# A change to a kernel

A Trainium2 kernel in raw Bass. Each change is traced through the code before it is run; then its result is given, and at the end why.

## The inputs

From the reference program:

~~~python
kernel_name = 'mk_xattn_seq_d2_seqx_r8_f318a0'
~~~

The reference program's inputs, by name, type and shape:

~~~text
x: float32 [64, 64, 128]
ctx_1024: float32 [64, 64, 128]
mask_BxS2_ik0: int32 [64, 64]
L0_xattn_w_qkv: float32 [128, 384]
L0_xattn_b_qkv: float32 [384]
L0_xattn_w_ckv: float32 [128, 256]
L0_xattn_b_ckv: float32 [256]
L0_xattn_g1: float32 [128]
L0_xattn_be1: float32 [128]
L0_xattn_g2: float32 [128]
L0_xattn_be2: float32 [128]
L0_xattn_gf: float32 [128]
L0_xattn_bf: float32 [128]
L0_xattn_w1: float32 [128, 512]
L0_xattn_b1: float32 [512]
L0_xattn_w2: float32 [512, 128]
L0_xattn_b2: float32 [128]
L1_xattn_ln_w: float32 [128]
L1_xattn_ln_b: float32 [128]
L1_xattn_wq: float32 [128, 128]
L1_xattn_bq: float32 [128]
L1_xattn_wk: float32 [128, 128]
L1_xattn_bk: float32 [128]
L1_xattn_wv: float32 [128, 128]
L1_xattn_bv: float32 [128]
L1_xattn_wo: float32 [128, 128]
L1_xattn_bo: float32 [128]
~~~

## The kernel

This version passes the check below. Parts that the changes do not touch are left out, as marked.

~~~python
from collections import namedtuple
from contextlib import ExitStack
import concourse.bass as bass
from concourse import mybir
ALU = mybir.AluOpType
ACT = mybir.ActivationFunctionType
AX_X = mybir.AxisListType.X
F32 = mybir.dt.float32
F16 = mybir.dt.float16
BF16 = mybir.dt.bfloat16
I32 = mybir.dt.int32
P = 128
B, T, D = 64, 64, 128
H, DH, F = 16, 8, 512
CB = 8
CHUNKS = B // CB
TOK = CB * T
TILES = TOK // P
FC = F // P
G = 4
HG = H // G
PARTS = 2
TERMS = 3
ROWS = TERMS * HG * DH
Q_PART = (0, 0, 1)
K_PART = (0, 1, 0)
PAIRS = H // 2
VW = 16
# ... lines 29 to 31 left out
CAUSAL = -1e30
N_VEC = 12 + FC
KEYMASK = 32768.0
FILL = 16 * TERMS * G
# ... lines 36 to 42 stand in the diff
def chunk(stage, i):
    return i.base - LAG[stage] + (0 if i.reg is None else i.reg)
def odd(stage, i):
    return (i.base - LAG[stage]) % 2
def runs(stage, i):
    return i.reg is not None or 0 <= i.base - LAG[stage] < CHUNKS
def unit_stage(t):
    return "ffn" if t < 5 else "out" if t < 9 else "in"
def layer(t):
    return 1 if 5 <= t < 9 else 0
# ... lines 53 to 74 stand in the diff
    ("x_t", 2, "a", "in", 0, "act"), ("k0", 2, "b", "in", 0, "dve"),
# ... lines 76 to 85 stand in the diff
READER = {name: who for name, _, _, _, _, who in JOB_LIST}
# ... lines 87 to 93 stand in the diff
POOLED = [("keep", "ffn"), ("mask_row", "ffn"), ("gain", "ffn"), ("offset", "ffn"), ("x1_b2", "ffn"),
# ... lines 95 to 105 stand in the diff
        t = name[1]
        return (runs(unit_stage(t), i) or (b, t) in STARTS) and ahead(i, t, 1) is not None
    return runs(stage, i)
def nth(events, i, name, who=None):
    names = [e[0] for e in events]
    def upto(b):
        whole = sum(happens(n, s, a) for a in range(FIRST, b) for n, s in events if who in (None, READER.get(n)))
        part = [e for e in events[:names.index(name) + 1] if who in (None, READER.get(e[0]))]
        return whole + sum(happens(n, s, b) for n, s in part if b >= FIRST)
    n = upto(i.base)
    if i.reg is None:
        return n
    period = len([e for e in events if who in (None, READER.get(e[0]))])
    assert n > 0 and upto(i.base + 1) - n == period
    return i.reg * period + n
def wait(engine, semaphore, value):
    if not isinstance(value, int) or value > 0:
        engine.wait_ge(semaphore, value)
# ... lines 124 to 129 left out
C_ID, C_HH = 0, P
CW = P + HG
C_IDB, C_EQ, C_HK, C_HQ = 0, P, 2 * P, 2 * P + T
CWB = C_HQ + 2 * T
C_S0 = 0
C_S1 = PAIRS * P
CWS = 2 * PAIRS * P
# ... lines 137 to 154 left out
def xattn_program(nc, io, consts, out):
    ctx = ExitStack()
    with ctx:
        def sb(name, shape, dt=F32):
            return ctx.enter_context(nc.sbuf_tensor(name, shape, dt))
        def two(name, shape, dt=F32):
            return [sb(f"{name}{n}", shape, dt) for n in (0, 1)]
        def sem(name):
            return ctx.enter_context(nc.semaphore(name))
        w_qkv = sb("w_qkv", [P, 3 * D])
        w_ckv = sb("w_ckv", [P, 2 * D])
        w1 = sb("w1", [P, F])
        w2 = sb("w2", [P, FC, D])
        w_t = sb("w_t", [P, 4, D])
        vectors = sb("vectors", [N_VEC, P])
        cols = sb("cols", [P, N_VEC])
        (G1, BE1, GF, BF, LW, LB, BQ0, BK0, BKC, BQ1, BK1, BV1) = range(12)
        B1 = 12
        row_g2 = sb("row_g2", [P, D])
        row_be2 = sb("row_be2", [P, D])
        row_b2 = sb("row_b2", [P, D])
        row_bv0 = sb("row_bv0", [P, D])
        row_bo = sb("row_bo", [P, D])
        half = sb("half", [P, TILES])
        cst = sb("cst", [P, CW + CWB])
        cstb = sb("cstb", [P, CWB], BF16)
        spread = sb("spread", [P, CWS], BF16)
        identity = cst[:, C_ID:C_ID + P]
        hh_mask = cst[:, C_HH:C_HH + HG]
# ... lines 184 to 191 left out
        normed_ft = sb("normed_ft", [P, TOK])
        ctx_t = two("ctx_t", [P, TOK])
        q_part = sb("q_part", [P, PARTS, TOK], F16)
        q_diag = sb("q_diag", [P, PARTS, CB, HG, T], F16)
        k_part = sb("k_part", [P, PARTS, CB, 2, T], F16)
        k1_part = sb("k1_part", [P, PARTS, TOK], F16)
        q_stack = two("q_stack", [P, G, CB, HG * T], F16)
        k_stack = two("k_stack", [P, G, CB, 2 * T], F16)
        q1_stack = sb("q1_stack", [P, G, CB, HG * T], F16)
        k1_stack = sb("k1_stack", [P, G, TOK], F16)
        v0 = two("v0", [P, CB, H, VW])
        v1 = sb("v1", [P, TILES, H, 2, VW])
        probs = two("probs", [P, H, T])
        top = sb("top", [P, 2, PAIRS])
        top_rep = two("top_rep", [P, TOPS], BF16)
        top_row = two("top_row", [P, P], BF16)
# ... lines 208 to 213 left out
        o_nat = sb("o_nat", [P, 2, D])
        x1 = two("x1", [P, TILES, D])
        x2 = two("x2", [P, TILES, D])
        hidden = sb("hidden", [P, FC, TOK])
        k1_full = sb("k1_full", [P, TOK])
# ... lines 219 to 225 stand in the diff
        bank = [ctx.enter_context(nc.psum_tensor(f"bank{n}", [P, 512], F32)) for n in range(8)]
# ... lines 227 to 232 stand in the diff
        s_cast = sem("s_cast")
# ... lines 234 to 239 stand in the diff
        s_job = sem("s_job")
        s_act_job = sem("s_act_job")
        s_dve_job = sem("s_dve_job")
        s_hi = sem("s_hi")
        s_diag = sem("s_diag")
        s_k1_lo = sem("s_k1_lo")
        s_kst = sem("s_kst")
        s_qst = sem("s_qst")
        s_k1st = sem("s_k1st")
        s_q1st = sem("s_q1st")
        s_pool = sem("s_pool")
        s_scores_q = sem("s_scores_q")
        s_top = sem("s_top")
        s_scores_k = sem("s_scores_k")
        s_probs = sem("s_probs")
        s_mixed = sem("s_mixed")
        s_o_t = sem("s_o_t")
        s_side = sem("s_side")
        s_side_read = sem("s_side_read")
        s_x1 = sem("s_x1")
        s_stored = sem("s_stored")
        s_step = sem("s_step")
        tokens = lambda a: a.rearrange("(c t b) q d -> c (b q) t d", c=CHUNKS, b=2)
        x_d, ctx_d, out_d = tokens(io["x"]), tokens(io["ctx_1024"]), tokens(out)
        mask_d = io["mask_BxS2_ik0"].rearrange("(c b) k -> c (b k)", c=CHUNKS)
        block = ctx.enter_context(nc.Block())
        def across(v):
            return v.partition_broadcast(P)
        col_of = [("L0_xattn_g1", 0), ("L0_xattn_be1", 0), ("L0_xattn_gf", 0), ("L0_xattn_bf", 0),
# ... lines 269 to 288 stand in the diff
            with engine.Fori(0, CHUNKS - 3, 2) as r:
                body(Body(r, 1))
                body(Body(r, 2))
            body(Body(None, CHUNKS - 1))
# ... lines 293 to 300 stand in the diff
            def body(i):
                diag = q_diag[:].rearrange("p a b h q -> p a b (h q)")
                if runs("in", i):
                    c = chunk("in", i)
                    wait(sp, s_x1, nth(RESIDUALS, after(i, -1), 5))
                    sp.dma_start(x_in[odd("in", i)][:], x_d[c]).then_inc(s_x, 16)
                    if i.base != FIRST:
# ... lines 308 to 330 stand in the diff
                    sp.dma_start(out_d[chunk("out", i)], result[:]).then_inc(s_stored, 16)
            pipeline(sp, body)
            sp.wait_ge(s_stored, 16 * CHUNKS)
        @block.gpsimd
        def _(pool):
            fills = [(half[:], -0.5), (v0[0][:], 0.0), (v0[1][:], 0.0), (top_row[0][:], 0.0), (top_row[1][:], 0.0),
                     (top_rep[0][:], 0.0), (top_rep[1][:], 0.0)]
# ... lines 338 to 361 stand in the diff
                    nc.gpsimd.tensor_tensor(normed_f[:], normed_f[:], rows(row_be2), ALU.add).then_inc(s_pool, 1)
                    root(i, "x1_again")
                    nc.gpsimd.tensor_tensor(x1[o][:], x1[o][:], rows(row_b2), ALU.add).then_inc(s_pool, 1)
# ... lines 365 to 374 stand in the diff
        def _(act):
            def job(i, name):
                wait(act, s_job, nth(JOBS, i, name))
                return dense_bank[BANK[name]]
            def exp(i, t):
                wait(act, s_scores_k, nth(UNITS, i, t))
# ... lines 381 to 385 left out
            def copy_mixed(i, t):
                wait(act, s_mixed, nth(UNITS, i, t))
                if t % 2:
                    wait(act, s_side, nth(SIDES, i, ("nat", t)))
                half_of = (t + 1) % 2
                if layer(t) == 0:
                    dst = o_t[:, :, half_of, :].rearrange("p (s a) q -> p a s q", s=2)
                    src = mixed[:, 0:256].rearrange("p (a s q) -> p a s q", a=2, s=2)
                else:
                    dst = o_t[:, :, half_of, :]
                    src = mixed[:, 0:256].rearrange("p (g q) -> p g q", g=G)
                nc.scalar.copy(dst, src).then_inc(s_o_t, 1)
            def mix(i, t):
                wait(act, s_side, nth(SIDES, i, ("back", t)))
                if i.base > 0:
                    wait(act, s_job, nth(JOBS, after(i, -1), "out"))
                at = 2 * P * BACK.index(t)
                nc.scalar.activation(
                    mix_t[:, at:at + 2 * P].rearrange("p (t s q) -> p s t q", t=2, s=2),
                    side[:, 0:2 * P].rearrange("p (s t q) -> p s t q", s=2, t=2), ACT.Identity,
                    bias=cols[:, BV1:BV1 + 1]).then_inc(s_side_read, 1)
            def high(i, name, dst, src, bias):
                nc.scalar.activation(dst, src, ACT.Identity, bias=cols[:, bias:bias + 1]).then_inc(s_hi, 1)
            def keys(name, i):
                return job(i, name)[:].rearrange("p (b k) -> p b k", k=T)
            def scaled(i, name, dst, gain, offset):
                nc.scalar.activation(dst[:], job(i, name)[:], ACT.Identity, scale=cols[:, gain:gain + 1],
                                     bias=cols[:, offset:offset + 1]).then_inc(s_act_job, 1)
            def dense(i, t, where):
                if (t, where) == (0, "a") and runs("out", i):
                    wait(act, s_diag, nth(DIAGS, after(i, -1), "q0"))
                    high(i, "q1", q_part[:, 0], job(i, "q1")[:], BQ1)
                if (t, where) == (1, "a") and runs("in", i):
                    nc.scalar.copy(ctx_t[odd("in", i)][:], job(i, "ctx_t")[:]).then_inc(s_act_job, 1)
                if (t, where) == (1, "b") and runs("in", i):
                    if i.base > FIRST:
                        wait(act, s_kst, FILL * chunk("in", i))
# ... lines 423 to 425 left out
                if (t, where) == (2, "b") and runs("in", i):
                    high(i, "k0", k_part[:, 0, :, 0, :], keys("k0", i), BK0)
                if (t, where) == (3, "a") and runs("in", i):
                    wait(act, s_diag, nth(DIAGS, i, "q1"))
# ... lines 430 to 447 stand in the diff
                        ins = nc.scalar.copy(v1[r, :, :, s, 0:DH], src[r])
                    ins.then_inc(s_act_job, 1)
                if (t, where) == (11, "b") and runs("ffn", i):
                    scaled(i, "x2_t", normed_ft, LW, LB)
            def body(i):
                for t in range(SLOTS):
                    unit = runs(unit_stage(t), i)
                    if unit:
                        exp(i, t)
                    if t in BACK and runs("out", i):
                        mix(i, t)
                    dense(i, t, "a")
# ... lines 460 to 481 stand in the diff
                    who = READER[other]
                    wait(pe, s_act_job if who == "act" else s_dve_job, nth(JOBS, before, other, who))
                return dense_bank[BANK[name]]
            def transposes(i, name, src):
# ... lines 486 to 489 left out
            def product(i, name, w, src):
                b = open_job(i, name)
                nc.tensor.matmul(b[:], w, src[:], start=True, stop=True).then_inc(s_job, 1)
# ... lines 493 to 498 left out
            def dense(i, t, where):
                o = odd("in", i)
                if (t, where) == (0, "a") and runs("out", i):
                    wait(pe, s_act_job, nth(JOBS, after(i, -1), "x2_t", "act"))
                    product(i, "q1", w_t[:, 0, :], normed_ft)
                if (t, where) == (1, "a") and runs("in", i):
                    pe.wait_ge(s_ctx, 16 * (chunk("in", i) + 1))
                    transposes(i, "ctx_t", ctx_in)
                if (t, where) == (1, "b") and runs("in", i):
                    wait(pe, s_act_job, nth(JOBS, i, "ctx_t", "act"))
# ... lines 509 to 512 left out
                if (t, where) == (2, "b") and runs("in", i):
                    wait(pe, s_act_job, nth(JOBS, i, "x_t", "act"))
# ... lines 515 to 517 left out
                if t in (4, 5) and where == "a" and runs("in", i):
                    name = ("v0a", "v0b")[t - 4]
                    b = open_job(i, name)
                    for n in range(4):
                        at = slice((4 * (t - 4) + n) * T, (4 * (t - 4) + n + 1) * T)
                        nc.tensor.matmul(b[0:T, n * D:(n + 1) * D], normed_t[:, at], w_qkv[:, 2 * D:3 * D],
                                         start=True, stop=True)
                        ins = nc.tensor.matmul(b[T:P, n * D:(n + 1) * D], ctx_t[o][:, at], w_ckv[:, D:2 * D],
                                               start=True, stop=True)
                    ins.then_inc(s_job, 1)
# ... lines 528 to 547 stand in the diff
                    transposes(i, "x2_t", normed_f)
                if (t, where) == (11, "c") and runs("out", i):
                    wait(pe, s_side_read, nth(SIDES, i, ("back", 10)))
                    by_tokens(i, "out", mix_t, w_t[:, 3, :])
            def by_query(i, t):
                c, b, o = chunk(unit_stage(t), i), place(t), odd(unit_stage(t), i)
# ... lines 554 to 561 stand in the diff
                            hide_key.unsqueeze(1).broadcast_to([P, 4, T]), start=True, stop=False,
                            skip_group_check=True)
                        for a in range(4):
                            g, half_of = 2 * n + a // 2, a % 2
# ... lines 566 to 570 left out
                    else:
                        s = 2 * b + n
                        for a in range(PAIRS):
                            ins = nc.tensor.matmul(
                                query_bank[n][:, a * T:(a + 1) * T],
# ... lines 576 to 582 stand in the diff
                    for m in (0, 1):
                        if layer(t) == 0:
                            nc.tensor.matmul(key_bank[n][:, 256 * m:256 * m + 256], k_stack[o][0:ROWS, 2 * n + m, b, :],
                                             q_stack[o][0:ROWS, 2 * n + m, b, :], start=(m == 0), stop=False,
# ... lines 587 to 595 left out
                wait(pe, s_side_read, nth(SIDES, j, ("top", slot)))
# ... lines 597 to 602 left out
            def top_to_rows(i, t, slot):
                wait(pe, s_top, nth(UNITS, i, t))
                wait(pe, s_side_read, nth(SIDES, slot[0], ("top", slot[1])) - 1)
                nc.tensor.transpose(side_rows, top_rep[t % 2][:], identity_b).then_inc(s_side, 1)
            def to_tokens(i, t):
                wait(pe, s_o_t, nth(UNITS, i, t) - 1 if runs(unit_stage(t), i) else nth(UNITS, i, t))
                wait(pe, s_side_read, nth(SIDES, i, ("nat", t)) - 1)
# ... lines 610 to 613 left out
            def to_features(i, t):
                wait(pe, s_side_read, nth(SIDES, i, ("back", t)) - 1)
# ... lines 616 to 618 left out
            def values(i, t):
                wait(pe, s_probs, nth(UNITS, i, t))
                wait(pe, s_o_t, nth(UNITS, i, t) - 1)
# ... lines 622 to 629 left out
                else:
                    for h in range(H):
                        j, g = h % 4, h // 4
                        ins = nc.tensor.matmul(
                            mixed[32 * j:32 * j + 32, T * g:T * g + T],
                            v1[:, b, h].rearrange("p s w -> p (s w)"), pr[:, h, :], start=True, stop=True)
                ins.then_inc(s_mixed, 1)
# ... lines 637 to 659 stand in the diff
            steps = [0]
            def step(ins):
# ... lines 662 to 673 stand in the diff
            def flat(a):
                return a[:].rearrange("p t d -> p (t d)")
            def norm_stats(i, name, src):
                for t in range(TILES):
                    ins = nc.vector.bn_stats(stat6[:, t, :], src[:, t, :])
# ... lines 679 to 684 left out
            def norm_rows(i, name, src, dst):
                wait(dve, s_rstd, nth(NORMS, i, name))
                for t in range(TILES):
                    ins = nc.vector.tensor_scalar(dst[:, t, :], src[:, t, :], mean_var[name][:, t, 0:1],
                                                  rstd[name][:, t:t + 1], ALU.subtract, ALU.mult)
                ins.then_inc(s_norm, 1)
            def low(i, name, src, bias, hi, lo):
# ... lines 692 to 714 stand in the diff
            def copy_rows(i, t, slot):
                wait(dve, s_side, nth(SIDES, slot[0], ("top", slot[1])))
                nc.vector.tensor_copy(top_row[t % 2][0:TOPS], side_rows).then_inc(s_side_read, 1)
            def normalize(i, t):
                wait(dve, s_side, nth(SIDES, i, ("nat", t)))
                if layer(t - 1) == 0:
# ... lines 721 to 725 left out
                    for s in (0, 1):
                        num = nat[:, s].rearrange("p (a w) -> p a w", w=32)[:, :, VW * s:VW * s + DH]
                        ins = nc.vector.tensor_tensor(
# ... lines 729 to 731 left out
                    wait(dve, s_side_read, nth(SIDES, i, ("nat", t)))
                    nc.vector.tensor_tensor(x1[o][:, tile, :], x_in[o][:, tile, :], o_nat[:, 0, :],
                                            ALU.add).then_inc(s_x1, 1)
                else:
# ... lines 736 to 738 left out
                    for s in (0, 1):
                        ins = nc.vector.tensor_tensor(
                            o_nat[:, s, :].rearrange("p (h d) -> p h d", d=DH), nat[:, :, s, 0:DH],
                            both[:, :, s].unsqueeze(2).broadcast_to([P, H, DH]), ALU.mult)
                    ins.then_inc(s_side_read, 1)
            def dense(i, t, where):
                o, f = odd("in", i), odd("ffn", i)
# ... lines 746 to 752 stand in the diff
                if (t, where) == (1, "b") and runs("in", i):
                    low(i, "k_ctx", job(i, "k_ctx")[:].rearrange("p (b k) -> p b k", k=T), BKC,
                        k_part[:, 0, :, 1, :], k_part[:, 1, :, 1, :])
                    if i.base > FIRST:
                        wait(dve, s_job, nth(JOBS, after(i, -1), "out"))
                    norm_rows(i, "x", x_in[o], normed)
                if (t, where) == (2, "b") and runs("in", i):
                    low(i, "k0", job(i, "k0")[:].rearrange("p (b k) -> p b k", k=T), BK0, k_part[:, 0, :, 0, :],
                        k_part[:, 1, :, 0, :])
                if (t, where) == (3, "a") and runs("in", i):
                    low(i, "q0", job(i, "q0")[:], BQ0, q_part[:, 0], q_part[:, 1])
                    if i.base > 0:
# ... lines 765 to 771 stand in the diff
                        v0[o][:, b:b + 4, :, 0:DH], job(i, name)[:].rearrange("p (b h d) -> p b h d", b=4, d=DH),
                        row_bv0[:].rearrange("p (h d) -> p h d", d=DH).unsqueeze(1).broadcast_to([P, 4, H, DH]),
                        ALU.add).then_inc(s_dve_job, 1)
# ... lines 775 to 777 left out
                if (t, where) == (5, "b") and runs("ffn", i):
                    if i.base > 0:
                        wait(dve, s_job, nth(JOBS, after(i, -1), "out"))
                    norm_rows(i, "x1", x1[f], normed_f)
                if (t, where) == (6, "b") and runs("ffn", i):
                    wait(dve, s_pool, nth(POOLED, i, "offset"))
# ... lines 784 to 801 stand in the diff
                    nc.vector.tensor_tensor(k1_part[:, 1], k1_full[:], k1_part[:, 0], ALU.subtract).then_inc(s_k1_lo, 1)
                if (t, where) == (11, "c") and runs("out", i):
                    wait(dve, s_pool, nth(POOLED, after(i, -1), "x2_bo"))
                    if i.base > 1 or i.reg is not None:
                        wait(dve, s_stored, 16 * chunk("out", i))
                    nc.vector.tensor_tensor(flat(result), job(i, "out")[:], flat(x2[odd("out", i)]),
                                            ALU.add).then_inc(s_dve_job, 1)
            def body(i):
# ... lines 810 to 829 stand in the diff
        "L0_xattn_b1", "L0_xattn_w2", "L0_xattn_b2", "L1_xattn_ln_w", "L1_xattn_ln_b", "L1_xattn_wq", "L1_xattn_bq",
        "L1_xattn_wk", "L1_xattn_bk", "L1_xattn_wv", "L1_xattn_bv", "L1_xattn_wo", "L1_xattn_bo"]
def kernel(**inputs):
# ... lines 833 to 837 left out
    arrays, io = {}, {}
    for name in _INS + ["constants"]:
        a = _np.ascontiguousarray(constants() if name == "constants" else inputs[name])
        arrays[f"in_{name}"] = a
        io[name] = nc.dram_tensor(f"in_{name}", a.shape, _mybir.dt.from_np(a.dtype), kind="ExternalInput").ap()
# ... lines 843 to 846 left out
~~~

## The check

Each version is built for the chip and then run in the instruction-level simulator with its race detector on. The run must end, and the outputs must be finite and agree with the reference within bounds. A version can fail by a data race, a semaphore race, a deadlock, NaN or inf, wrong values, a read of memory that it has not written, or a refusal by the build. The simulator fills memory that was never written with NaN and refuses most reads of bytes that still belong to an earlier tile.

## Change 1, to the kernel above

~~~diff
--- before.py
+++ after.py
@@ -36,7 +36,7 @@
 Body = namedtuple("Body", "reg base")
 FIRST, LAST = -1, CHUNKS
 SLOTS = 12
-STARTS = ((FIRST, 8), (LAST, 4))
+STARTS = ((FIRST, 8), (0, 8), (LAST, 4))
 LAG = {"in": -1, "ffn": 0, "out": 1}
 def after(i, n=1):
     return Body(i.reg, i.base + n)
@@ -53,22 +53,13 @@
 def place(t):
     return t + 3 if t < 5 else t - 5 if t < 9 else t - 9
 def ahead(i, t, n):
-    b = i
-    while n:
-        t += 1
-        if t == SLOTS:
-            b, t = after(b), 0
-        if b.base > LAST or (b.base == LAST and i.base < LAST):
+    for _ in range(n):
+        i, t = (after(i), 0) if t == SLOTS - 1 else (i, t + 1)
+        if not runs(unit_stage(t), i):
             return None
-        n -= runs(unit_stage(t), b)
-    return b, t
+    return i, t
 def behind(i, t):
-    while True:
-        t -= 1
-        if t < 0:
-            i, t = after(i, -1), SLOTS - 1
-        if runs(unit_stage(t), i) or (i.base, t) in STARTS:
-            return i, t
+    return (i, t - 1) if t else (after(i, -1), SLOTS - 1)
 JOB_LIST = [
     ("q1", 0, "a", "out", 1, "dve"),
     ("ctx_t", 1, "a", "in", 0, "act"), ("k_ctx", 1, "b", "in", 0, "dve"),
@@ -76,10 +67,10 @@
     ("q0", 3, "a", "in", 0, "dve"),
     ("v0a", 4, "a", "in", 0, "dve"), ("v0b", 5, "a", "in", 0, "dve"),
     ("f_t", 7, "b", "ffn", 1, "act"),
-    ("w1_0", 8, "a", "ffn", 1, "act"), ("w1_1", 8, "b", "ffn", 1, "act"),
-    ("w1_2", 9, "a", "ffn", 1, "act"), ("w1_3", 9, "b", "ffn", 1, "act"),
-    ("w2", 10, "a", "ffn", 1, "dve"), ("k1", 10, "b", "ffn", 1, "dve"),
-    ("v1", 11, "a", "ffn", 1, "act"), ("x2_t", 11, "b", "ffn", 1, "act"),
+    ("w1_0", 8, "b", "ffn", 0, "act"), ("w1_1", 8, "b", "ffn", 1, "act"),
+    ("w1_2", 8, "b", "ffn", 0, "act"), ("w1_3", 8, "b", "ffn", 1, "act"),
+    ("w2", 9, "b", "ffn", 0, "dve"), ("k1", 10, "a", "ffn", 1, "dve"),
+    ("v1", 10, "b", "ffn", 0, "act"), ("x2_t", 11, "b", "ffn", 1, "act"),
     ("out", 11, "c", "out", 1, "dve")]
 JOBS = [(name, stage) for name, _, _, stage, _, _ in JOB_LIST]
 BANK = {name: bank for name, _, _, _, bank, _ in JOB_LIST}
@@ -87,7 +78,7 @@
 UNITS = [(t, unit_stage(t)) for t in range(SLOTS)]
 NORMS = [("x", "in"), ("x1", "ffn"), ("x1_again", "ffn"), ("x2", "ffn")]
 HIGHS = [("q1", "out"), ("k_ctx", "in"), ("k0", "in"), ("q0", "in"), ("k1", "ffn")]
-DIAGS = [("q1", "out"), ("q0", "in")]
+DIAGS = [("q1_hi", "out"), ("q1", "out"), ("q0_hi", "in"), ("q0", "in")]
 NAT = {1: "ffn", 3: "ffn", 5: "ffn", 7: "out", 9: "out", 11: "in"}
 BACK = (8, 10)
 RESIDUALS = [(t, NAT[t]) for t in (1, 3, 5, 11)]
@@ -95,11 +86,11 @@
           ("x2_bo", "ffn")]
 SIDES = []
 for _t in range(SLOTS):
-    SIDES.append((("top", _t), "top"))
     if _t in NAT:
         SIDES.append((("nat", _t), NAT[_t]))
     if _t in BACK:
         SIDES.append((("back", _t), "out"))
+    SIDES.append((("top", _t), "top"))
 def happens(name, stage, b):
     i = Body(None, b)
     if stage == "top":
@@ -219,7 +210,7 @@
         mix_t = sb("mix_t", [P, TOK])
         mask_in = sb("mask_in", [P, TOK], I32)
         keep = sb("keep", [P, TOK])
-        mask_row = sb("mask_row", [P, TOK], F16)
+        mask_row = two("mask_row", [P, TOK], F16)
         result = sb("result", [P, TILES, D])
         w_nat = k1_full
         spread_in = hidden
@@ -227,6 +218,9 @@
         query_bank, key_bank, dense_bank, side, mixed = bank[0:2], bank[2:4], bank[4:6], bank[6], bank[7]
         side_rows = side[0:TOPS, 0:P // 2].bitcast(BF16)
         s_const = sem("s_const")
+        s_late = sem("s_late")
+        s_cols = sem("s_cols")
+        s_cols_read = sem("s_cols_read")
         s_wt = sem("s_wt")
         s_wt_read = sem("s_wt_read")
         s_setup = sem("s_setup")
@@ -234,6 +228,7 @@
         s_x = sem("s_x")
         s_ctx = sem("s_ctx")
         s_mask = sem("s_mask")
+        s_taken = sem("s_taken")
         s_var = sem("s_var")
         s_rstd = sem("s_rstd")
         s_norm = sem("s_norm")
@@ -269,20 +264,20 @@
                   ("L1_xattn_ln_w", 0), ("L1_xattn_ln_b", 0), ("L0_xattn_b_qkv", 0),
                   ("L0_xattn_b_qkv", D), ("L0_xattn_b_ckv", 0), ("L1_xattn_bq", 0),
                   ("L1_xattn_bk", 0), ("L1_xattn_bv", 0)]
-        loads = [(cst[:], consts[:, 0:CW + CWB]),
-                 (spread_in[:].rearrange("p a b -> p (a b)"), consts[:, CW + CWB:CW + CWB + CWS])]
-        loads += [(w_nat[:, n * D:(n + 1) * D], io[f"L1_xattn_{w}"]) for n, w in enumerate(("wq", "wk", "wv", "wo"))]
-        loads += [(vectors[n:n + 1, :], io[v][o:o + D].rearrange("(a p) -> a p", a=1))
-                  for n, (v, o) in enumerate(col_of)]
-        loads += [(vectors[B1:B1 + FC, :], io["L0_xattn_b1"].rearrange("(c p) -> c p", p=P))]
-        loads += [(w_qkv[:], io["L0_xattn_w_qkv"]), (w_ckv[:], io["L0_xattn_w_ckv"]),
-                  (w1[:], io["L0_xattn_w1"]),
-                  (w2[:], io["L0_xattn_w2"].rearrange("(c p) n -> p c n", p=P))]
-        loads += [(row_g2[:], across(io["L0_xattn_g2"])), (row_be2[:], across(io["L0_xattn_be2"])),
-                  (row_b2[:], across(io["L0_xattn_b2"])), (row_bo[:], across(io["L1_xattn_bo"])),
-                  (row_bv0[0:T], io["L0_xattn_b_qkv"][2 * D:3 * D].partition_broadcast(T)),
-                  (row_bv0[T:P], io["L0_xattn_b_ckv"][D:2 * D].partition_broadcast(T))]
-        N_CONST = 16 * len(loads)
+        first_loads = [(cst[:], consts[:, 0:CW + CWB])]
+        first_loads += [(vectors[n:n + 1, :], io[v][o:o + D].rearrange("(a p) -> a p", a=1))
+                        for n, (v, o) in enumerate(col_of)]
+        first_loads += [(vectors[B1:B1 + FC, :], io["L0_xattn_b1"].rearrange("(c p) -> c p", p=P)),
+                        (w_ckv[:], io["L0_xattn_w_ckv"]), (w_qkv[:], io["L0_xattn_w_qkv"]),
+                        (row_bv0[0:T], io["L0_xattn_b_qkv"][2 * D:3 * D].partition_broadcast(T)),
+                        (row_bv0[T:P], io["L0_xattn_b_ckv"][D:2 * D].partition_broadcast(T))]
+        late_loads = [(spread_in[:].rearrange("p a b -> p (a b)"), consts[:, CW + CWB:CW + CWB + CWS])]
+        late_loads += [(w_nat[:, n * D:(n + 1) * D], io[f"L1_xattn_{w}"])
+                       for n, w in enumerate(("wq", "wk", "wv", "wo"))]
+        late_loads += [(w1[:], io["L0_xattn_w1"]), (w2[:], io["L0_xattn_w2"].rearrange("(c p) n -> p c n", p=P)),
+                       (row_g2[:], across(io["L0_xattn_g2"])), (row_be2[:], across(io["L0_xattn_be2"])),
+                       (row_b2[:], across(io["L0_xattn_b2"])), (row_bo[:], across(io["L1_xattn_bo"]))]
+        N_CONST, N_LATE = 16 * len(first_loads), 16 * len(late_loads)
         def pipeline(engine, body):
             body(Body(None, -1))
             body(Body(None, 0))
@@ -293,8 +288,8 @@
             body(Body(None, CHUNKS))
         @block.sync
         def _(sp):
-            def fill(stack, part, order, filled):
-                for t in range(TERMS):
+            def fill(stack, part, order, filled, terms=range(TERMS)):
+                for t in terms:
                     for g in range(G):
                         rows = slice(HG * DH * g, HG * DH * (g + 1))
                         sp.dma_start(stack[HG * DH * t:HG * DH * (t + 1), g], part[rows, order[t]]).then_inc(filled, 16)
@@ -308,23 +303,27 @@
                         wait(sp, s_act_job, nth(JOBS, after(i, -1), "ctx_t", "act"))
                     sp.dma_start(ctx_in[:], ctx_d[c]).then_inc(s_ctx, 16)
                 if i.base == FIRST:
-                    for dst, src in loads:
+                    for dst, src in first_loads:
                         sp.dma_start(dst, src).then_inc(s_const, 16)
                 if runs("ffn", i):
                     wait(sp, s_pool, nth(POOLED, after(i, -1), "mask_row"))
                     sp.dma_start(mask_in[:], mask_d[chunk("ffn", i)].partition_broadcast(P)).then_inc(s_mask, 16)
                 if runs("out", i):
+                    wait(sp, s_diag, nth(DIAGS, i, "q1_hi"))
+                    fill(q1_stack, diag, Q_PART, s_q1st, (0, 1))
                     wait(sp, s_diag, nth(DIAGS, i, "q1"))
-                    fill(q1_stack, diag, Q_PART, s_q1st)
+                    fill(q1_stack, diag, Q_PART, s_q1st, (2,))
                 if runs("in", i):
                     wait(sp, s_dve_job, nth(JOBS, i, "k0", "dve"))
                     fill(k_stack[odd("in", i)], k_part[:].rearrange("p a b s k -> p a b (s k)"), K_PART, s_kst)
+                    wait(sp, s_diag, nth(DIAGS, i, "q0_hi"))
+                    fill(q_stack[odd("in", i)], diag, Q_PART, s_qst, (0, 1))
                     wait(sp, s_diag, nth(DIAGS, i, "q0"))
-                    fill(q_stack[odd("in", i)], diag, Q_PART, s_qst)
+                    fill(q_stack[odd("in", i)], diag, Q_PART, s_qst, (2,))
                 if runs("ffn", i):
                     wait(sp, s_k1_lo, chunk("ffn", i) + 1)
                     fill(k1_stack, k1_part, K_PART, s_k1st)
-                    sp.dma_start(k1_stack[ROWS:ROWS + 1], mask_row[ROWS:ROWS + 1].unsqueeze(1).broadcast_to(
+                    sp.dma_start(k1_stack[ROWS:ROWS + 1], mask_row[odd("ffn", i)][ROWS:ROWS + 1].unsqueeze(1).broadcast_to(
                         [1, G, TOK])).then_inc(s_k1st, 16)
                 if runs("out", i):
                     wait(sp, s_dve_job, nth(JOBS, i, "out", "dve"))
@@ -338,24 +337,33 @@
             fills += [(v0[n][:, :, :, DH:DH + 1], 1.0) for n in (0, 1)]
             fills += [(v1[:], 0.0), (v1[0:T, :, :, 0, DH:DH + 1], 1.0), (v1[T:P, :, :, 1, DH:DH + 1], 1.0),
                       (k1_stack[ROWS:P], 0.0), (q1_stack[ROWS:P], 0.0), (q1_stack[ROWS:ROWS + 1], KEYMASK)]
+            def set_up():
+                for n, (dst, value) in enumerate(fills):
+                    nc.gpsimd.memset(dst, value).then_inc(s_setup, 1)
+                    pool.wait_ge(s_setup, n + 1)
             def root(i, name):
                 wait(pool, s_var, nth(NORMS, i, name))
                 nc.gpsimd.tensor_tensor(rstd[name][:], var_eps[name][:], half[:], ALU.pow).then_inc(s_rstd, 1)
             def rows(v):
                 return v[:].unsqueeze(1).broadcast_to([P, TILES, D])
             def body(i):
+                if i.base == FIRST:
+                    for dst, src in late_loads:
+                        nc.gpsimd.dma_start(dst, src).then_inc(s_late, 16)
+                    set_up()
+                if runs("ffn", i):
+                    wait(pool, s_mask, 16 * (chunk("ffn", i) + 1))
+                    wait(pool, s_dve_job, nth(JOBS, after(i, -1), "out", "dve"))
                 if runs("in", i):
                     root(i, "x")
+                if i.base == 0:
+                    pool.wait_ge(s_late, N_LATE)
                 if runs("ffn", i):
                     o = odd("ffn", i)
-                    wait(pool, s_mask, 16 * (chunk("ffn", i) + 1))
-                    wait(pool, s_dve_job, nth(JOBS, after(i, -1), "out", "dve"))
-                    if i.base > 0:
-                        wait(pool, s_k1st, (FILL + 16) * chunk("ffn", i))
+                    nc.gpsimd.tensor_scalar(keep[:], mask_in[:], 0, 0, ALU.is_equal, ALU.is_equal).then_inc(s_pool, 1)
+                    nc.gpsimd.tensor_scalar(mask_row[o][:], mask_in[:], 0, -KEYMASK, ALU.is_equal,
+                                            ALU.mult).then_inc(s_pool, 1)
                     root(i, "x1")
-                    nc.gpsimd.tensor_scalar(keep[:], mask_in[:], 0, 0, ALU.is_equal, ALU.is_equal).then_inc(s_pool, 1)
-                    nc.gpsimd.tensor_scalar(mask_row[:], mask_in[:], 0, -KEYMASK,
-                                            ALU.is_equal, ALU.mult).then_inc(s_pool, 1)
                     wait(pool, s_norm, nth(NORMS, i, "x1"))
                     nc.gpsimd.tensor_tensor(normed_f[:], normed_f[:], rows(row_g2), ALU.mult).then_inc(s_pool, 1)
                     wait(pool, s_pool, nth(POOLED, i, "gain"))
@@ -365,10 +373,6 @@
                     root(i, "x2")
                     wait(pool, s_norm, nth(NORMS, i, "x2"))
                     nc.gpsimd.tensor_tensor(x2[o][:], x2[o][:], rows(row_bo), ALU.add).then_inc(s_pool, 1)
-            for n, (dst, value) in enumerate(fills):
-                nc.gpsimd.memset(dst, value).then_inc(s_setup, 1)
-                pool.wait_ge(s_setup, n + 1)
-            pool.wait_ge(s_const, N_CONST)
             pipeline(pool, body)
         N_FILLS = 15
         @block.scalar
@@ -430,18 +434,18 @@
                     high(i, "q0", q_part[:, 0], job(i, "q0")[:], BQ0)
                 if (t, where) == (7, "b") and runs("ffn", i):
                     scaled(i, "f_t", normed_ft, GF, BF)
-                if t in (8, 9) and runs("ffn", i) and where != "c":
-                    f = 2 * (t - 8) + (where == "b")
-                    if f == 0 and i.base > 0:
+                if (t, where) == (8, "b") and runs("ffn", i):
+                    if i.base > 0:
                         wait(act, s_job, nth(JOBS, after(i, -1), "out"))
-                    nc.scalar.activation(hidden[:, f, :], job(i, f"w1_{f}")[:], ACT.Gelu,
-                                         bias=cols[:, B1 + f:B1 + f + 1]).then_inc(s_act_job, 1)
-                if (t, where) == (10, "b") and runs("ffn", i):
+                    for f in range(FC):
+                        nc.scalar.activation(hidden[:, f, :], job(i, f"w1_{f}")[:], ACT.Gelu,
+                                             bias=cols[:, B1 + f:B1 + f + 1]).then_inc(s_act_job, 1)
+                if (t, where) == (10, "a") and runs("ffn", i):
                     wait(act, s_dve_job, nth(JOBS, i, "k1", "dve"))
                     if i.base > 0:
                         wait(act, s_k1st, (FILL + 16) * chunk("ffn", i))
                     nc.scalar.copy(k1_part[:, 0], k1_full[:]).then_inc(s_hi, 1)
-                if (t, where) == (11, "a") and runs("ffn", i):
+                if (t, where) == (10, "b") and runs("ffn", i):
                     src = job(i, "v1")[:].rearrange("p (t h d) -> p t h d", t=TILES, d=DH)
                     for s in (0, 1):
                         r = slice(T * s, T * s + T)
@@ -460,22 +464,20 @@
                     dense(i, t, "b")
                     if unit:
                         copy_mixed(i, t)
-            act.wait_ge(s_wt, 1)
-            nc.scalar.copy(w_t[:].rearrange("p w n -> p (w n)"), query_bank[0][:])
-            nc.scalar.copy(cols[:], query_bank[1][:, 0:N_VEC]).then_inc(s_wt_read, 1)
-            act.wait_ge(s_wt_read, 1)
+                    if (i.base, t) == (FIRST, 11):
+                        act.wait_ge(s_wt, 1)
+                        nc.scalar.copy(w_t[:].rearrange("p w n -> p (w n)"), dense_bank[1][:]).then_inc(s_wt_read, 1)
+            act.wait_ge(s_cols, 1)
+            nc.scalar.copy(cols[:], query_bank[1][:, 0:N_VEC]).then_inc(s_cols_read, 1)
+            act.wait_ge(s_cols_read, 1)
             act.wait_ge(s_setup, N_FILLS)
             pipeline(act, body)
         @block.tensor
         def _(pe):
             pe.wait_ge(s_const, N_CONST)
-            for n in range(4):
-                ins = nc.tensor.transpose(query_bank[0][:, n * D:(n + 1) * D], w_nat[:, n * D:(n + 1) * D], identity)
-            ins = nc.tensor.transpose(query_bank[1][:, 0:N_VEC], vectors[:], cst[0:N_VEC, C_ID:C_ID + N_VEC])
-            ins.then_inc(s_wt, 1)
-            pe.wait_ge(s_wt_read, 1)
-            pe.wait_ge(s_cast, 4)
-            pe.wait_ge(s_setup, N_FILLS)
+            nc.tensor.transpose(query_bank[1][:, 0:N_VEC], vectors[:], cst[0:N_VEC, C_ID:C_ID + N_VEC]).then_inc(
+                s_cols, 1)
+            pe.wait_ge(s_cols_read, 1)
             def open_job(i, name):
                 before, other = job_before(i, name)
                 if before.base >= FIRST:
@@ -528,20 +530,21 @@
                 if (t, where) == (7, "b") and runs("ffn", i):
                     wait(pe, s_norm, nth(NORMS, i, "x1_again"))
                     transposes(i, "f_t", normed_f)
-                if t in (8, 9) and runs("ffn", i) and where != "c":
-                    f = 2 * (t - 8) + (where == "b")
+                if (t, where) == (8, "b") and runs("ffn", i):
                     wait(pe, s_act_job, nth(JOBS, i, "f_t", "act"))
-                    product(i, f"w1_{f}", w1[:, f * P:(f + 1) * P], normed_ft)
-                if (t, where) == (10, "a") and runs("ffn", i):
+                    for f in range(FC):
+                        product(i, f"w1_{f}", w1[:, f * P:(f + 1) * P], normed_ft)
+                if (t, where) == (9, "b") and runs("ffn", i):
                     b = open_job(i, "w2")
+                    wait(pe, s_act_job, nth(JOBS, i, "w1_3", "act"))
                     for n in range(TILES):
                         for f in range(FC):
                             ins = nc.tensor.matmul(b[:, n * D:(n + 1) * D], hidden[:, f, n * P:(n + 1) * P],
                                                    w2[:, f, :], start=(f == 0), stop=(f == FC - 1))
                     ins.then_inc(s_job, 1)
+                if (t, where) == (10, "a") and runs("ffn", i):
+                    product(i, "k1", w_t[:, 1, :], ctx_t[odd("ffn", i)])
                 if (t, where) == (10, "b") and runs("ffn", i):
-                    product(i, "k1", w_t[:, 1, :], ctx_t[odd("ffn", i)])
-                if (t, where) == (11, "a") and runs("ffn", i):
                     by_tokens(i, "v1", ctx_t[odd("ffn", i)], w_t[:, 2, :])
                 if (t, where) == (11, "b") and runs("ffn", i):
                     wait(pe, s_norm, nth(NORMS, i, "x2"))
@@ -554,8 +557,8 @@
                 if t in (5, 9):
                     pe.wait_ge(s_kst if t == 9 else s_k1st, (FILL if t == 9 else FILL + 16) * (c + 1))
                     pe.wait_ge(s_qst if t == 9 else s_q1st, FILL * (c + 1))
-                wait(pe, s_top, nth(UNITS, i, t) - 1)
                 for n in (0, 1):
+                    wait(pe, s_taken, 2 * (nth(UNITS, i, t) - 1) - 1 + n)
                     if layer(t) == 0:
                         nc.tensor.matmul(
                             query_bank[n][:].rearrange("p (a k) -> p a k", a=4)[:, :, 0:T], eye_query,
@@ -576,7 +579,7 @@
                                 q1_stack[:, a // 2, s, P * (a % 2):P * (a % 2) + P],
                                 k1_stack[:, a // 2, s * T:(s + 1) * T], start=(a == 0), stop=(a == PAIRS - 1),
                                 skip_group_check=True)
-                ins.then_inc(s_scores_q, 1)
+                    ins.then_inc(s_scores_q, 1)
             def by_key(i, t):
                 b, o = place(t), odd(unit_stage(t), i)
                 for n in (0, 1):
@@ -637,23 +640,33 @@
             def body(i):
                 for t in range(SLOTS):
                     unit = runs(unit_stage(t), i)
+                    if (i.base, t) == (FIRST, 8):
+                        pe.wait_ge(s_cast, 4)
+                        pe.wait_ge(s_setup, N_FILLS)
+                        pe.wait_ge(s_late, N_LATE)
                     if (i.base, t) in STARTS:
                         by_query(i, t + 1)
                     if unit:
                         by_key(i, t)
-                    if (unit or (i.base, t) in STARTS) and ahead(i, t, 1):
-                        top_to_rows(*ahead(i, t, 1), (i, t))
                     if t in NAT and runs(NAT[t], i):
                         to_tokens(i, t)
                     if t in BACK and runs("out", i):
                         to_features(i, t)
                     dense(i, t, "a")
+                    if (unit or (i.base, t) in STARTS) and ahead(i, t, 1):
+                        top_to_rows(*ahead(i, t, 1), (i, t))
                     if (unit or (i.base, t) in STARTS) and ahead(i, t, 2):
                         by_query(*ahead(i, t, 2))
                     dense(i, t, "b")
                     if unit:
                         values(i, t)
                     dense(i, t, "c")
+                    if (i.base, t) == (FIRST, 11):
+                        for n in range(4):
+                            ins = nc.tensor.transpose(dense_bank[1][:, n * D:(n + 1) * D], w_nat[:, n * D:(n + 1) * D],
+                                                      identity)
+                        ins.then_inc(s_wt, 1)
+                        pe.wait_ge(s_wt_read, 1)
             pipeline(pe, body)
         @block.vector
         def _(dve):
@@ -662,12 +675,14 @@
                 steps[0] += 1
                 ins.then_inc(s_step, 1)
                 dve.wait_ge(s_step, steps[0])
-            dve.wait_ge(s_const, N_CONST)
-            dve.wait_ge(s_setup, N_FILLS)
-            nc.vector.tensor_copy(cstb[:], cst[:, CW:CW + CWB]).then_inc(s_cast, 1)
-            nc.vector.tensor_copy(spread[:], spread_in[:].rearrange("p a b -> p (a b)")).then_inc(s_cast, 1)
-            for n in (0, 1):
-                nc.vector.tensor_copy(top_row[n][T:P], cst[T:P, CW + C_HQ:CW + C_HQ + 2 * T]).then_inc(s_cast, 1)
+            def set_up():
+                dve.wait_ge(s_const, N_CONST)
+                dve.wait_ge(s_late, N_LATE)
+                dve.wait_ge(s_setup, N_FILLS)
+                nc.vector.tensor_copy(cstb[:], cst[:, CW:CW + CWB]).then_inc(s_cast, 1)
+                nc.vector.tensor_copy(spread[:], spread_in[:].rearrange("p a b -> p (a b)")).then_inc(s_cast, 1)
+                for n in (0, 1):
+                    nc.vector.tensor_copy(top_row[n][T:P], cst[T:P, CW + C_HQ:CW + C_HQ + 2 * T]).then_inc(s_cast, 1)
             def job(i, name):
                 wait(dve, s_job, nth(JOBS, i, name))
                 return dense_bank[BANK[name]]
@@ -692,23 +707,23 @@
                 wait(dve, s_hi, nth(HIGHS, i, name))
                 nc.vector.scalar_tensor_tensor(out=lo, in0=src, scalar=cols[:, bias:bias + 1], in1=hi, op0=ALU.add,
                                                op1=ALU.subtract).then_inc(s_dve_job, 1)
-            def diagonal(i, name):
-                wait(dve, s_dve_job, nth(JOBS, i, name, "dve"))
-                for a in range(PARTS):
-                    for s in range(HG):
-                        ins = nc.vector.tensor_scalar(
-                            q_diag[:, a, :, s, :], q_part[:, a, :].rearrange("p (b q) -> p b q", q=T),
-                            hh_mask[:, s:s + 1], None, ALU.mult)
+            def diagonal(a):
+                for s in range(HG):
+                    ins = nc.vector.tensor_scalar(
+                        q_diag[:, a, :, s, :], q_part[:, a, :].rearrange("p (b q) -> p b q", q=T),
+                        hh_mask[:, s:s + 1], None, ALU.mult)
                 ins.then_inc(s_diag, 1)
             def take_top(i, t):
-                wait(dve, s_scores_q, nth(UNITS, i, t))
+                dve.wait_ge(s_scores_q, 2 * nth(UNITS, i, t) - 1)
                 w = 4 if layer(t) == 0 else 8
                 maxima = top[:].rearrange("p n a -> p (n a)")
                 for n in (0, 1):
-                    ins = nc.vector.tensor_reduce(maxima[:, w * n:w * n + w],
-                                                  query_bank[n][:].rearrange("p (a k) -> p a k", a=w), AX_X, ALU.max,
-                                                  negate=True)
-                step(ins)
+                    if n == 1:
+                        dve.wait_ge(s_scores_q, 2 * nth(UNITS, i, t))
+                    nc.vector.tensor_reduce(maxima[:, w * n:w * n + w],
+                                            query_bank[n][:].rearrange("p (a k) -> p a k", a=w), AX_X, ALU.max,
+                                            negate=True).then_inc(s_taken, 1)
+                dve.wait_ge(s_taken, 2 * nth(UNITS, i, t))
                 step(nc.vector.tensor_copy(top_rep[t % 2][:, 0:2 * w], maxima[:, 0:2 * w]))
                 nc.vector.tensor_tensor(top_rep[t % 2][:, 2 * w:4 * w], maxima[:, 0:2 * w],
                                         top_rep[t % 2][:, 0:2 * w], ALU.subtract).then_inc(s_top, 1)
@@ -746,7 +761,10 @@
                 if (t, where) == (0, "a") and runs("out", i):
                     low(i, "q1", job(i, "q1")[:], BQ1, q_part[:, 0], q_part[:, 1])
                     wait(dve, s_qst, FILL * (chunk("ffn", i) + 1 if runs("ffn", i) else CHUNKS))
-                    diagonal(i, "q1")
+                    diagonal(0)
+                if (t, where) == (0, "b") and runs("out", i):
+                    wait(dve, s_dve_job, nth(JOBS, i, "q1", "dve"))
+                    diagonal(1)
                 if (t, where) == (1, "a") and runs("in", i):
                     dve.wait_ge(s_x, 16 * (chunk("in", i) + 1))
                     norm_stats(i, "x", x_in[o])
@@ -765,7 +783,10 @@
                         wait(dve, s_q1st, FILL * (chunk("out", i) + 1))
                     elif i.base > FIRST:
                         wait(dve, s_qst, FILL * chunk("in", i))
-                    diagonal(i, "q0")
+                    diagonal(0)
+                if (t, where) == (3, "b") and runs("in", i):
+                    wait(dve, s_dve_job, nth(JOBS, i, "q0", "dve"))
+                    diagonal(1)
                 if t in (4, 5) and where == "a" and runs("in", i):
                     name, b = ("v0a", "v0b")[t - 4], 4 * (t - 4)
                     nc.vector.tensor_tensor(
@@ -784,18 +805,19 @@
                     norm_stats(i, "x1_again", normed_f)
                 if (t, where) == (7, "a") and runs("ffn", i):
                     norm_rows(i, "x1_again", normed_f, normed_f)
-                if (t, where) == (10, "a") and runs("ffn", i):
+                if (t, where) == (9, "b") and runs("ffn", i):
                     wait(dve, s_pool, nth(POOLED, i, "x1_b2"))
                     nc.vector.tensor_tensor(flat(x2[f]), job(i, "w2")[:], flat(x1[f]), ALU.add).then_inc(s_dve_job, 1)
                     wait(dve, s_dve_job, nth(JOBS, i, "w2", "dve"))
                     norm_stats(i, "x2", x2[f])
-                if (t, where) == (10, "b") and runs("ffn", i):
+                if (t, where) == (10, "a") and runs("ffn", i):
                     if i.base > 0:
                         wait(dve, s_hi, nth(HIGHS, after(i, -1), "k1"))
                     wait(dve, s_pool, nth(POOLED, i, "keep"))
                     nc.vector.scalar_tensor_tensor(
                         out=k1_full[:], in0=job(i, "k1")[:], scalar=cols[:, BK1:BK1 + 1], in1=keep[:], op0=ALU.add,
                         op1=ALU.mult).then_inc(s_dve_job, 1)
+                if (t, where) == (10, "b") and runs("ffn", i):
                     norm_rows(i, "x2", x2[f], normed_f)
                 if (t, where) == (11, "a") and runs("ffn", i):
                     wait(dve, s_hi, nth(HIGHS, i, "k1"))
@@ -810,20 +832,20 @@
                 steps[0] = 0
                 for t in range(SLOTS):
                     unit = runs(unit_stage(t), i) or (i.base, t) in STARTS
+                    if (i.base, t) == (FIRST, 8):
+                        set_up()
                     if (i.base, t) in STARTS:
                         take_top(i, t + 1)
-                    if unit and ahead(i, t, 1):
-                        copy_rows(*ahead(i, t, 1), (i, t))
                     if t in NAT and runs(NAT[t], i):
                         normalize(i, t)
                     dense(i, t, "a")
+                    if unit and ahead(i, t, 1):
+                        copy_rows(*ahead(i, t, 1), (i, t))
                     if unit and ahead(i, t, 2):
                         take_top(*ahead(i, t, 2))
                     dense(i, t, "b")
                     dense(i, t, "c")
                 dve.sem_clear(s_step)
-            dve.wait_ge(s_cast, 4)
-            dve.wait_ge(s_wt_read, 1)
             pipeline(dve, body)
 _INS = ["x", "ctx_1024", "mask_BxS2_ik0", "L0_xattn_w_qkv", "L0_xattn_b_qkv", "L0_xattn_w_ckv", "L0_xattn_b_ckv",
         "L0_xattn_g1", "L0_xattn_be1", "L0_xattn_g2", "L0_xattn_be2", "L0_xattn_gf", "L0_xattn_bf", "L0_xattn_w1",
~~~

### Trace

1. Hunks, in order.
- STARTS gains (0, 8); `ahead` and `behind` no longer skip idle units.
- JOB_LIST moves w1_0..w1_3 to slot 8b, w2 to 9b, k1 to 10a and v1 to 10b, and changes dense banks.
- DIAGS gets q1_hi and q0_hi. SIDES puts nat and back before top.
- mask_row becomes two buffers; s_late, s_cols, s_cols_read and s_taken are new.
- Loads split into first (SP) and late (Pool).
- SP fills the query stacks in two parts.
- Pool: set-up moves into the body, mask work moves, and the s_k1st wait goes.
- ACT and PE: the job moves, and w_t made after slot 11 of the first body.
- PE and DVE: s_scores_q and s_taken counted per bank, side order changed, `set_up` at (FIRST, 8).

2. Unit walk. Base -1 runs 9..11, base 0 runs 0..4 and 9..11, bases 1..6 run all, base 7 runs 0..8, base 8 runs 5..8. At (-1, 8) the start issues 9, then `ahead` gives 9 and 10. At (0, 3) ahead 2 meets idle 5 and gives None; at (0, 4) ahead 1 is None. The new start (0, 8) issues 9, then 10. At base 7, slot 7 gives 8 and None, and slot 8 gives None. At (8, 4) the start issues 5, then 6. Each running unit gets exactly one `by_query` and one `take_top`. `behind` gives 8 for (0, 9) and 4 for (8, 5), both with a top event, and (base-1, 11) for slot 0. `happens` uses the same condition as the engine loops, so the counts agree.

3. Loop counts. `nth` asserts one period between base and base+1. SIDES has 12+6+2 = 20 events at base 1, all happening. For ("top", 11) at base 0 the difference is the whole of base 1, 20. The dve "out" count from base 0 is 12, then 21, and the dve period is 9. These agree.

4. Does s_taken protect the query banks? For the u-th unit PE waits `2 * (nth(UNITS, i, t) - 1) - 1 + n`: u=1 gives -1 and 0, no wait; u=2 gives 1 and 2; u=96 gives 189 and 190. DVE adds one per reduce, bank 0 then bank 1, so each value is the previous unit's read of that bank. DVE waits s_scores_q at 2u-1 and 2u, and PE increments inside the `n` loop. The maxima are read after `dve.wait_ge(s_taken, 2 * nth(UNITS, i, t))`. PE and DVE may overlap, but in different banks, which the Trainium skill's PSUM page allows.

5. Without the s_top wait, can top_rep be overwritten early? Unit x+2 writes top_rep[x%2]. DVE did `copy_rows` for x in slot x-1, behind s_side from the transpose that reads it. The slot-x take comes later. top_row likewise: the copy for x+1 waits on a PE transpose issued after `by_key(i, x)`, hence after the reader of x-1.

6. Side bank order. PE does to_tokens, to_features, dense a, top. DVE does normalize, dense a, copy_rows, and ACT does mix before its dense a. That is the new SIDES order. Back 8 waits for the previous event, top 7, which follows nat 7, so o_nat is ready. Back 10 follows nat 9 and top 9; at bases 7 and 8, where top 9 is absent, it follows nat 9 directly.

7. Jobs. PE order is f_t, w1_0..3, w2, k1, v1, x2_t, out, as listed; the ACT and DVE subsequences match too. In 8b, w1_2 reuses bank 0 and waits on the ACT read of w1_0. ACT reaches that read after exp(8) and mix, whose PE producers precede 8b. Does w2 read unfinished hidden? `wait(pe, s_act_job, nth(JOBS, i, "w1_3", "act"))` closes that. The body of `job_before` is left out.

8. k1 and v1. DVE 10a writes k1_full, ACT 10a waits for that job, then for s_k1st, then copies; DVE 11a forms the low part. No later PE step is needed by them. v1 at 10b is issued after values(8), the last reader of the old v1. x2_t writes normed_ft after the w1 products; norm_rows x2 follows w2's job, hence f_t's reads of normed_f.

9. Query parts. diagonal(0) reads only q_part[:, 0], ordered by s_hi in `low`. diagonal(1) waits for the DVE job. High q0 waits for "q1", the second event, and high q1 for the earlier "q0". Q_PART = (0, 0, 1): 8 DMAs of part 0 and 4 of part 1 make 192 = FILL. Consumers and overwriters wait only for full FILL totals, as the DMA page of the Trainium skill requires for completion. DVE 3a's s_q1st wait is met because diagonal(1) of q1 ran in 0b.

10. Is mask_row safe without Pool's s_k1st wait? Base i+2 rewrites the buffer read by the DMA of base i. In base i+1 ACT 10a waits `(FILL + 16) * chunk("ffn", i)`, covering that DMA; DVE 11a waits on ACT, then does out; Pool at i+2 waits on that out. The DMA's read follows k1_lo, and DVE 9b had waited for x1_b2, later than mask_row in POOLED. keep and mask_in are ordered by out and by SP's own mask_row wait. s_pool order stays keep, mask_row, gain.

11. Start-up. Who fills cst, w_ckv, w_qkv and row_bv0 before use? The first loads, which PE waits on; DVE reaches hh_mask and row_bv0 only behind PE jobs. cols is read by DVE after s_hi, and ACT waited s_cols_read. v0 is zeroed by Pool while DVE has not yet waited s_setup: DVE writes it at 4a, after norm_rows x waited s_rstd, and Pool's root follows `set_up`. Fills number 7+2+3+3 = 15 = N_FILLS.

12. Late loads: 11 DMAs, 176. PE waits s_cast, s_setup and s_late at (FIRST, 8), Pool waits s_late at base 0 before row_g2, and DVE waits before reading spread_in. hidden is first overwritten at base 0 slot 8, behind PE jobs after s_cast. w_nat is transposed at (FIRST, 11) into dense_bank[1], which has no job at base -1; PE waits s_wt_read, and k1_full is overwritten only at base 0 slot 10. ACT takes w_t after its copy_mixed(11), whose values(11) PE already issued.

13. Cycles? Pool waits for the previous out before root x; DVE needs that rstd only in slot 1b. SP reaches the mask load before the q1 waits. At (0, 8) by_query(9) needs s_kst, filled after k0 in slot 2b. No loop of waits appears.

14. The forecast is a pass. The riskiest new access is the write of mask_row without its s_k1st wait, closed by two buffers and `wait(pool, s_dve_job, nth(JOBS, after(i, -1), "out", "dve"))`. What remains uncertain is the left-out lines of `job_before` and `by_key`.

Verdict before the run: it passes the check (chance of passing: 83 in 100).

### Result

The version passed the check.

## Why change 1 passed

A near version deadlocked:

~~~text
DeadlockException: Deadlock detected!
simulate(): machine quiescent with 24 timeline(s) still parked — deadlock:
  core 0 I-126: parked on SemWait { wait: SyncWait { sync_type: semaphore, id: 119, ant_name: Some("s_diag"), wait_mode: sem_ge_imm, wait_value: Some(4), wait_reg: None }, receive_overhead_ns: 0 }
  core 0 I-1527: parked on SemWait { wait: SyncWait { sync_type: semaphore, id: 122, ant_name: Some("s_qst"), wait_mode: sem_ge_imm, wait_value: Some(384), wait_reg: None }, receive_overhead_ns: 12 }
[cut]
~~~

From that version to this one:

~~~diff
--- before.py
+++ after.py
@@ -37,5 +37,5 @@
 FIRST, LAST = -1, CHUNKS
 SLOTS = 12
-STARTS = ((FIRST, 8), (LAST, 4))
+STARTS = ((FIRST, 8), (0, 8), (LAST, 4))
 LAG = {"in": -1, "ffn": 0, "out": 1}
 def after(i, n=1):
@@ -54,20 +54,11 @@
     return t + 3 if t < 5 else t - 5 if t < 9 else t - 9
 def ahead(i, t, n):
-    b = i
-    while n:
-        t += 1
-        if t == SLOTS:
-            b, t = after(b), 0
-        if b.base > LAST or (b.base == LAST and i.base < LAST):
+    for _ in range(n):
+        i, t = (after(i), 0) if t == SLOTS - 1 else (i, t + 1)
+        if not runs(unit_stage(t), i):
             return None
-        n -= runs(unit_stage(t), b)
-    return b, t
+    return i, t
 def behind(i, t):
-    while True:
-        t -= 1
-        if t < 0:
-            i, t = after(i, -1), SLOTS - 1
-        if runs(unit_stage(t), i) or (i.base, t) in STARTS:
-            return i, t
+    return (i, t - 1) if t else (after(i, -1), SLOTS - 1)
 JOB_LIST = [
     ("q1", 0, "a", "out", 1, "dve"),
~~~

The place most likely to break is chunk 1's first query block, unit 9 of base 0, because the change moves `diagonal(1)` for q0 to slot 3b.

In the near version `ahead` skips the idle units 5 to 8 of base 0, so at (0, 3) two steps ahead is unit 9. PE then runs `by_query` for it before dense b of slot 3 and waits `s_qst` at FILL * 2 = 384. SP issues the last four fills only after `nth(DIAGS, i, "q0")` = 4: two events at base -1, two at base 0. DVE makes the fourth in `diagonal(1)` at 3b, but `take_top(*ahead(i, t, 2))` stands earlier in that slot and waits for PE's scores.

The message shows the `s_diag` 4 and `s_qst` 384 waits; they are likely SP and PE. DVE's wait is not in the printed part and follows from the code.

This version returns None at (0, 3), since `if not runs(unit_stage(t), i):` stops at unit 5. `STARTS` with (0, 8) issues unit 9 after 3b. The kernel before the change also looked ahead over idle units, but formed both parts in 3a, before `take_top`. The rule, that an engine cannot wait for work its own later instruction enables, comes from the code's order and the message.

On a chip. No chip run of this version is shown, and a pass in the simulator leaves that open.

The trace in hindsight. The forecast was right. Step 2 holds the deciding fact: ahead 2 at (0, 3) gives None, and the new start issues 9 at (0, 8). Its counts recompute, as do 20 side events, 12 and 21, 189 and 190, FILL 192, 15 fills and 176.

Step 13 is thin at the real risk: for `by_query(9)` it names `s_kst` only, not `s_qst` at 384 nor `diagonal(1)` in 3b, and step 14 ranks mask_row above it. So the trace notes the new start without saying which cycle it prevents.

The pass settles, for the simulator, the doubts left by the omitted `job_before` (step 7) and `by_key` (step 14).

To carry over. When an operand's production is split and its second half moved later in a slot, check every lookahead that consumes it, above all in start-up bodies where idle units are skipped, against the producing engine's own earlier waits.
